# A change to a kernel

A Trainium2 kernel in raw Bass. Each change is traced through the code before it is run; then its result is given, and at the end why.

## The inputs

From the reference program:

~~~python
kernel_name = 'mk_adj_resnorm_d2_adj_r2_2b2326'
~~~

The reference program's inputs, by name, type and shape:

~~~text
x: float32 [32, 256, 128]
adj: float32 [256, 256]
L0_gnn_Wg0: float32 [128, 128]
L0_gnn_bg0: float32 [128]
L0_gnn_Wg1: float32 [128, 128]
L0_gnn_bg1: float32 [128]
L0_gnn_Wih: float32 [4, 512, 128]
L0_gnn_Whh: float32 [4, 512, 128]
L0_gnn_bih: float32 [4, 512]
L0_gnn_bhh: float32 [4, 512]
L1_gnn_W_lin: float32 [128, 128]
L1_gnn_W_val: float32 [128, 128]
L1_gnn_a: float32 [4, 32]
L1_gnn_W_out: float32 [128, 128]
L1_gnn_src: int32 [256]
L1_gnn_dst: int32 [256]
~~~

## The kernel

This version passes the check below. Parts that the changes do not touch are left out, as marked.

~~~python
from contextlib import ExitStack
import concourse.bass as bass
from concourse import mybir
F32 = mybir.dt.float32
F32R = mybir.dt.float32r
I32 = mybir.dt.int32
ALU = mybir.AluOpType
ACT = mybir.ActivationFunctionType
AX_X = mybir.AxisListType.X
P = 128
BIG = 1e30
GATE_I, GATE_G, GATE_F, GATE_O = range(4)
GATE_ROW = {GATE_I: 0, GATE_F: 1, GATE_G: 2, GATE_O: 3}
# ... lines 14 to 29 left out
    for n, st in enumerate(steps):
# ... lines 31 to 40 left out
def build(nc, x, adjT, adj, layers, WihT, WhhT, bih, bhh, linear, heads, src, ends, out):
    NK = x.shape[0]
    B = 2 * NK
    JT = x.shape[3]
    T = JT * P
    D = x.shape[4]
    SK = WihT.shape[1]
    G4 = 4 * D
    E = src.shape[1]
    ET = E // P
    NH = heads.shape[1]
    DH = D // NH
    BH = B * NH
    assert (D, T, E, BH, SK) == (P, 2 * P, 2 * P, P, 4)
    PB = 2 * T
    HB = B // 2
    HPAD = 4 * NH
    SLOPE, EPS_LN, EPS_LOG = 0.2, 1e-5, 1e-8
    JW = {1: [32] * 8, 2: [32] * 4, 3: [28, 28, 29], 4: [32, 32]}
    STEPS = lstm_steps(T, SK, JW)
# ... lines 61 to 63 left out
    stacks = {k: ExitStack() for k in ("all", "weights", "first", "lstm", "edges", "graph", "rows")}
    def sb(stack, name, shape, dt=F32):
        return stacks[stack].enter_context(nc.sbuf_tensor(name, shape, dt))
# ... lines 67 to 74 stand in the diff
    bias_hh = sb("all", "bias_hh", [P, SK, 4])
    bias_gate = sb("all", "bias_gate", [P, SK, 4])
    ident = sb("all", "ident", [P, P])
# ... lines 78 to 84 stand in the diff
    log_adj = sb("all", "log_adj", [P, ET])
    eps_ln = sb("all", "eps_ln", [P, 1])
    hT_hi = sb("all", "hT_hi", [P, T, B], F32R)
    hT_lo = sb("all", "hT_lo", [P, T, B], F32R)
# ... lines 89 to 96 left out
    picked = sb("weights", "picked", [P, T])
    wl_hi = sb("weights", "wl_hi", [P, 2, SK, G4], F32R)
# ... lines 99 to 106 stand in the diff
    adjT_raw = sb("first", "adjT_raw", [P, JT, T])
    layers_raw = sb("first", "layers_raw", [P, 4, D])
    wl_raw = sb("first", "wl_raw", [P, 2, SK, G4])
    x_hi = [sb("first", f"x_hi{i}", [P, 2, JT, D], F32R) for i in range(2)]
# ... lines 111 to 118 stand in the diff
    iota_ci = sb("first", "iota_ci", [P, JT], I32)
    ends_i = sb("first", "ends_i", [P, E], I32)
    ends_ci = sb("first", "ends_ci", [P, ET, 2], I32)
    key_row = sb("first", "key_row", [P, E])
    key_col = sb("first", "key_col", [P, ET])
    less = sb("first", "less", [P, ET, E])
    rank = sb("first", "rank", [P, ET])
# ... lines 126 to 133 left out
    values = sb("edges", "values", [P, NK, 2 * ET, D])
    x1 = sb("edges", "x1", [P, NK, 2 * JT, D])
    attn = sb("edges", "attn", [P, B, ET, NH])
    stat = [sb("edges", f"stat{i}", [P, 2 * JT, 6]) for i in range(2)]
    mv = [sb("edges", f"mv{i}", [P, 2 * JT, 2]) for i in range(2)]
    head_at = [sb("edges", f"head_at{i}", [P, 2, 2, HPAD + BH], F32R) for i in range(2)]
# ... lines 140 to 142 left out
    std = [sb("edges", f"std{i}", [P, 2 * JT]) for i in range(2)]
    rstd = [sb("edges", f"rstd{i}", [P, 2 * JT]) for i in range(2)]
    shift = [sb("edges", f"shift{i}", [P, 2 * JT]) for i in range(2)]
    hsum = [sb("graph", f"hsum{i}", [P, 2, T]) for i in range(2)]
# ... lines 147 to 154 stand in the diff
    lr_lo = [sb("graph", f"lr_lo{i}", [P, 2, E], F32R) for i in range(2)]
    stacks["graph"].close()
    run_f = sb("rows", "run_f", [P, E])
    run_b = sb("rows", "run_b", [P, E])
    top = sb("rows", "top", [P, E])
    ex = sb("rows", "ex", [P, E])
    den = sb("rows", "den", [P, E])
# ... lines 162 to 171 stand in the diff
    ps = stacks["all"].enter_context(nc.psum_tensor("ps", [P, 8, 512], F32))
    ps_z = [ps[:, i, :] for i in range(2)]
    ps_h1 = [ps[:, 2 + i, :] for i in range(2)]
    ps_u = [ps[:, 4 + i, :] for i in range(2)]
    ps_h2 = [ps[:, 6 + i, :] for i in range(2)]
    ps_gv = [ps[:, 2 * i:2 * i + 2, :] for i in range(2)]
    ps_t = ps[:, 4, :]
    ps_q = ps[:, 5, :]
    ps_v = ps[:, 6, :]
    ps_s = ps[:, 7, 0:E]
    ps_y = [ps[:, i, :] for i in range(2)]
    ps_o = [ps[:, 2 + i, :] for i in range(2)]
    def sem(name):
        return stacks["all"].enter_context(nc.semaphore(name))
    first_in, small_in, wl_in, ends_in = (sem(s) for s in ("first_in", "small_in", "wl_in", "ends_in"))
    x_in = [sem("x_in0"), sem("x_in1")]
    out_done = [sem("out_done0"), sem("out_done1")]
    consts, iotas, ones_ready = sem("consts"), sem("iotas"), sem("ones_ready")
# ... lines 190 to 196 stand in the diff
    head_ready, log_ready, bias_ready = sem("head_ready"), sem("log_ready"), sem("bias_ready")
    graph_dve, graph_pe = sem("graph_dve"), sem("graph_pe")
    gate_ps = [sem(f"gate_ps{g}") for g in range(4)]
    gate_sb = [sem(f"gate_sb{g}") for g in range(4)]
    in_gate, keep_gate, c_ready, tanh_ready = (sem(s) for s in ("in_gate", "keep_gate", "c_ready", "tanh_ready"))
# ... lines 202 to 213 stand in the diff
        if isinstance(value, int) and value <= 0:
            return
        eng.wait_ge(s, value)
    def every_other(j, par):
        return 16 * (j // 2 + 1) if isinstance(j, int) else j * 8 + (16 - 8 * par)
    def stages(eng, n, last, head, body, ahead=0):
        for i in range(head):
            body(i, i % 2)
        stop = n - ahead - (n - ahead - head) % 2
        with eng.Fori(head, stop - 1, 2) as i:
            body(i, head % 2)
            body(i + 1, (head + 1) % 2)
        for i in range(stop, n + last):
            body(i, i % 2)
    def valid(j, n=NK):
        return not isinstance(j, int) or 0 <= j < n
# ... lines 230 to 236 left out
    def lstm_loop(eng, step, before=None, after=None):
# ... lines 238 to 298 left out
        for par in range(2):
            sp.wait_ge(out_done[par], 16 * NK // 2)
    @block.gpsimd
    def _(pool):
# ... lines 303 to 325 left out
        def link(ins):
            keys[0] += 1
            ins.then_inc(pool_prep, 1)
            pool.wait_ge(pool_prep, keys[0])
# ... lines 330 to 342 left out
        def h_low(n, st, par, w0=None):
# ... lines 344 to 347 left out
            if s < p - 1:
                last = nc.gpsimd.tensor_tensor(flat(h_rec_lo[slot], nw), o, flat(h_rec_hi[slot], nw).bitcast(F32), ALU.subtract)
            else:
                his, los = halves(windows(hT_hi, p), w0, nw, s), halves(windows(hT_lo, p), w0, nw, s)
                for h in range(2):
                    last = nc.gpsimd.tensor_tensor(los[h], o[:, h, :].rearrange("f (w b) -> f w b", b=HB),
                                                   his[h].bitcast(F32), ALU.subtract)
            last.then_inc(h_split, 1)
        lstm_loop(pool, h_low)
        def hsum_make(j, par):
            ge(pool, t_ps, j - 1)
            hi = hT_hi[:, :, bass.ds(j * 2, 2)].rearrange("f t b -> f b t").bitcast(F32)
            lo = hT_lo[:, :, bass.ds(j * 2, 2)].rearrange("f t b -> f b t").bitcast(F32)
            nc.gpsimd.tensor_tensor(hsum[par][:, :, :], hi, lo, ALU.add).then_inc(hs_ready, 1)
# ... lines 362 to 392 stand in the diff
        def first(i, par):
            if valid(i):
                act.wait_ge(x_in[par], every_other(i, par))
                ge(act, z_ps, i - 1)
                nc.scalar.copy(x_hi[par][:, :, :, :], xs[par][:, :, :, :]).then_inc(x_high, 1)
            if valid(i - 1):
                act.wait_ge(z_ps, i)
# ... lines 400 to 406 stand in the diff
            if valid(i - 4):
                act.wait_ge(h2_ps, i - 3)
                nc.scalar.activation(hT_hi[:, :, bass.ds((i - 4) * 2, 2)].rearrange("f t b -> f b t"),
                                     ps_h2[par].rearrange("f (b t) -> f b t", b=2), ACT.Relu).then_inc(h2_high, 1)
        stages(act, NK, 4, 6, first)
        def gates(n, st, par, w0=None):
            p, s, nw, slot, f = st["p"], st["s"], st["nw"], st["slot"], st["full"]
            for g in range(4):
                if g == GATE_F and s == 0:
                    continue
                act.wait_ge(gate_ps[g], (f if g == GATE_F else n) + 1)
                ge(act, h_split if g == GATE_O else c_ready, n - 1)
                r = GATE_ROW[g]
                nc.scalar.activation(flat(gate[g][par], nw), ps[:, 2 * g:2 * g + 2, 0:nw * HB], GATE_FUNC[g],
                                     bias=bias_gate[:, p - 1, r:r + 1]).then_inc(gate_sb[g], 1)
# ... lines 422 to 445 left out
        for n in range(N1 + 2 * N2, NS):
            gates(n, STEPS[n], n % 2)
# ... lines 448 to 513 stand in the diff
        def first(i, par):
            if valid(i - 1):
# ... lines 516 to 525 stand in the diff
                                        u_hi[1 - par][:, :, :, :].rearrange("p b j d -> p (b j d)").bitcast(F32),
                                        ALU.subtract).then_inc(u_split, 1)
            if valid(i - 4):
                dve.wait_ge(h2_high, i - 3)
                b2 = bass.ds((i - 4) * 2, 2)
                nc.vector.scalar_tensor_tensor(out=hT_lo[:, :, b2].rearrange("f t b -> f b t"),
                                               in0=ps_h2[par].rearrange("f (b t) -> f b t", b=2), scalar=0.0,
                                               in1=hT_hi[:, :, b2].rearrange("f t b -> f b t").bitcast(F32),
                                               op0=ALU.max, op1=ALU.subtract).then_inc(h2_split, 1)
        stages(dve, NK, 4, 6, first)
        count = [0]
        def link(ins):
            count[0] += 1
            ins.then_inc(graph_dve, 1)
            dve.wait_ge(graph_dve, count[0])
# ... lines 541 to 547 left out
        def set_up(n):
# ... lines 549 to 571 left out
            if n == ENDS_STEP + 4:
                for j in range(ET):
                    link(nc.vector.tensor_scalar(scatter[:, j, :], iota_row[:, :], ends_sc[:, j, 0:1], None, ALU.is_equal))
# ... lines 575 to 582 stand in the diff
        def update(n, st, par, w0=None):
            p, s, nw, slot, f = st["p"], st["s"], st["nw"], st["slot"], st["full"]
# ... lines 585 to 587 left out
            dve.wait_ge(gate_sb[GATE_I], n + 1)
            dve.wait_ge(gate_sb[GATE_G], n + 1)
            if s == 0:
                nc.vector.tensor_tensor(c, gi, gg, ALU.mult).then_inc(c_ready, 1)
            else:
                nc.vector.tensor_tensor(gg, gi, gg, ALU.mult).then_inc(in_gate, 1)
                dve.wait_ge(gate_sb[GATE_F], f + 1)
                nc.vector.tensor_tensor(gf, gf, c, ALU.mult).then_inc(keep_gate, 1)
                dve.wait_ge(in_gate, f + 1)
                dve.wait_ge(keep_gate, f + 1)
                nc.vector.tensor_tensor(c, gg, gf, ALU.add).then_inc(c_ready, 1)
            dve.wait_ge(tanh_ready, n + 1)
            dve.wait_ge(gate_sb[GATE_O], n + 1)
            nc.vector.tensor_tensor(go, go, flat(tanh_c[par], nw), ALU.mult).then_inc(h_ready, 1)
# ... lines 602 to 608 left out
        lstm_loop(dve, update, after=set_up)
        for par in range(2):
            link(nc.vector.memset(head_at[par][:, :, :, :].bitcast(F32), 0.0))
        def graph(i, par):
            if valid(i):
                dve.wait_ge(t_ps, i + 1)
                dve.wait_ge(x_in[par], every_other(i, par) + 16 * NK // 2)
# ... lines 616 to 655 stand in the diff
                dve.wait_ge(log_ready, 1)
                dve.wait_ge(consts, 1)
                for j in range(ET):
                    link(nc.vector.tensor_scalar(log_diag[:, j, :], ident[:, :], log_adj[:, j:j + 1], None, ALU.mult))
# ... lines 660 to 666 stand in the diff
            ins.then_inc(soft_dve, 1)
            dve.wait_ge(soft_dve, soft[0])
        dve.wait_ge(s_ps, NK)
# ... lines 670 to 683 left out
        for j in range(ET):
            chain(nc.vector.tensor_copy(attn[:, :, j, :], ps_t[:, j * BH:(j + 1) * BH].rearrange("p (b h) -> p b h", h=NH)))
        assert soft[0] == SOFT_ATTN
# ... lines 687 to 732 stand in the diff
            return nc.tensor.matmul(out_, lhsT, rhs, start=start, stop=stop, skip_group_check=True)
        pe.wait_ge(ones_ready, 1)
        pe.wait_ge(dve_prep, 1)
        terms = [(part, j) for part in (adjT_hi, adjT_lo) for j in range(JT)]
        for n, (part, j) in enumerate(terms):
# ... lines 738 to 747 left out
        def first(i, par):
            if valid(i):
                pe.wait_ge(x_split, i + 1)
                ge(pe, z_split, i - 1)
                adj_product(ps_z[par], x_hi[par], x_lo[par]).then_inc(z_ps, 1)
# ... lines 753 to 782 stand in the diff
            if n == ENDS_STEP:
                pe.wait_ge(graph_dve, GRAPH_ORDER)
                pe.wait_ge(gate_sb[GATE_F], STEPS[n]["full"])
# ... lines 786 to 800 left out
        def gates(n, st, par, w0=None):
            p, s, nw, slot, f = st["p"], st["s"], st["nw"], st["slot"], st["full"]
            w0 = st["w0"] if w0 is None else w0
            x_parts = {"hi": halves(windows(hT_hi, p), w0, nw, s), "lo": halves(windows(hT_lo, p), w0, nw, s)}
# ... lines 805 to 827 stand in the diff
            ge(pe, y_ready, j)
            for b in range(2):
                for t in range(JT):
                    c = (b * JT + t) * P
# ... lines 832 to 845 stand in the diff
            if valid(i + 1):
                rows_of(i + 1, 1 - par)
            if isinstance(i, int) and i == 6:
                pe.wait_ge(log_ready, 2)
# ... lines 850 to 910 stand in the diff
    import numpy as np
    import concourse.bacc as bacc
# ... lines 913 to 923 left out
    Bn, T, D = x.shape
    a = arr(L1_gnn_a)
    NH, DH = a.shape
# ... lines 927 to 929 left out
    JT = T // P
# ... lines 931 to 951 left out
~~~

## The check

Each version is built for the chip and then run in the instruction-level simulator with its race detector on. The run must end, and the outputs must be finite and agree with the reference within bounds. A version can fail by a data race, a semaphore race, a deadlock, NaN or inf, wrong values, a read of memory that it has not written, or a refusal by the build. The simulator fills memory that was never written with NaN and refuses most reads of bytes that still belong to an earlier tile.

## Change 1, to the kernel above

~~~diff
--- before.py
+++ after.py
@@ -67,8 +67,8 @@
     xs = [sb("all", f"xs{i}", [P, 2, JT, D]) for i in range(2)]
     ones = sb("all", "ones", [P, P], F32R)
     lin_raw = sb("all", "lin_raw", [P, 3, D])
-    lin_hi = sb("all", "lin_hi", [P, 3, D], F32R)
-    lin_lo = sb("all", "lin_lo", [P, 3, D], F32R)
+    lin_hi = sb("all", "lin_hi", [P, D], F32R)
+    lin_lo = sb("all", "lin_lo", [P, D], F32R)
     head_raw = sb("all", "head_raw", [P, NH])
     head_pad = sb("all", "head_pad", [P, 2, HPAD + NH], F32R)
     bias_ih = sb("all", "bias_ih", [P, SK, 4])
@@ -78,7 +78,7 @@
     iota_row = sb("all", "iota_row", [P, T])
     iota_col = sb("all", "iota_col", [P, JT])
     gather = sb("all", "gather", [P, JT, 2, E], F32R)
-    scatter = sb("all", "scatter", [P, ET, T], F32R)
+    scatter = sb("all", "scatter", [P, ET, T])
     same = sb("all", "same", [P, E + 1])
     pen = sb("all", "pen", [P, E + 1])
     adj_edge = sb("all", "adj_edge", [P, ET])
@@ -99,8 +99,8 @@
     wl_lo = sb("weights", "wl_lo", [P, 2, SK, G4], F32R)
     adjT_hi = sb("first", "adjT_hi", [P, JT, T], F32R)
     adjT_lo = sb("first", "adjT_lo", [P, JT, T], F32R)
-    wg_hi = [sb("first", f"wg{i}_hi", [P, D], F32R) for i in range(2)]
-    wg_lo = [sb("first", f"wg{i}_lo", [P, D], F32R) for i in range(2)]
+    wg_hi = sb("first", "wg_hi", [P, D], F32R)
+    wg_lo = sb("first", "wg_lo", [P, D], F32R)
     bias0 = sb("first", "bias0", [P, D], F32R)
     bias1 = sb("first", "bias1", [P, D], F32R)
     degree = sb("first", "degree", [P, 2, T], F32R)
@@ -111,8 +111,7 @@
     x_lo = [sb("first", f"x_lo{i}", [P, 2, JT, D], F32R) for i in range(2)]
     z_hi = [sb("first", f"z_hi{i}", [P, PB], F32R) for i in range(2)]
     z_lo = [sb("first", f"z_lo{i}", [P, PB], F32R) for i in range(2)]
-    h1_hi = [sb("first", f"h1_hi{i}", [P, PB], F32R) for i in range(2)]
-    h1_lo = [sb("first", f"h1_lo{i}", [P, PB], F32R) for i in range(2)]
+    h1 = [sb("first", f"h1_{i}", [P, PB]) for i in range(2)]
     u_hi = [sb("first", f"u_hi{i}", [P, 2, JT, D], F32R) for i in range(2)]
     u_lo = [sb("first", f"u_lo{i}", [P, 2, JT, D], F32R) for i in range(2)]
     iota_i = sb("first", "iota_i", [P, T], I32)
@@ -147,8 +146,9 @@
     y = [sb("graph", f"y{i}", [P, 2 * JT, D]) for i in range(2)]
     x1_hi = [sb("graph", f"x1_hi{i}", [P, 2 * JT, D], F32R) for i in range(2)]
     x1_lo = [sb("graph", f"x1_lo{i}", [P, 2 * JT, D], F32R) for i in range(2)]
-    gv_hi = [sb("graph", f"gv_hi{i}", [P, 2, 2, E], F32R) for i in range(2)]
-    gv_lo = [sb("graph", f"gv_lo{i}", [P, 2, 2, E], F32R) for i in range(2)]
+    both_hi = [sb("graph", f"both_hi{i}", [P, 2, E], F32R) for i in range(2)]
+    both_lo = [sb("graph", f"both_lo{i}", [P, 2, E], F32R) for i in range(2)]
+    dst_x = [sb("graph", f"dst_x{i}", [P, 2, E]) for i in range(2)]
     qs = [sb("graph", f"qs{i}", [P, 2, E]) for i in range(2)]
     lr = [sb("graph", f"lr{i}", [P, 2, E]) for i in range(2)]
     lr_hi = [sb("graph", f"lr_hi{i}", [P, 2, E], F32R) for i in range(2)]
@@ -162,10 +162,7 @@
     rden = sb("rows", "rden", [P, E])
     weight = sb("rows", "weight", [P, E])
     vs = [sb("rows", f"vs{i}", [P, 2 * ET, D]) for i in range(2)]
-    vs_hi = [sb("rows", f"vs_hi{i}", [P, 2 * ET, D], F32R) for i in range(2)]
-    vs_lo = [sb("rows", f"vs_lo{i}", [P, 2 * ET, D], F32R) for i in range(2)]
-    yt_hi = [sb("rows", f"yt_hi{i}", [P, 2, T], F32R) for i in range(2)]
-    yt_lo = [sb("rows", f"yt_lo{i}", [P, 2, T], F32R) for i in range(2)]
+    yt = [sb("rows", f"yt{i}", [P, 2, T]) for i in range(2)]
     res = [sb("rows", f"res{i}", [P, 2 * JT, D]) for i in range(2)]
     stacks["rows"].close()
     stacks["edges"].close()
@@ -190,7 +187,7 @@
     act_prep, dve_prep, pe_prep, pool_prep = (sem(s) for s in ("act_prep", "dve_prep", "pe_prep", "pool_prep"))
     x_high, x_split = sem("x_high"), sem("x_split")
     z_ps, z_high, z_split = sem("z_ps"), sem("z_high"), sem("z_split")
-    h1_ps, h1_high, h1_split = sem("h1_ps"), sem("h1_high"), sem("h1_split")
+    h1_ps, h1_ready = sem("h1_ps"), sem("h1_ready")
     u_ps, u_high, u_split = sem("u_ps"), sem("u_high"), sem("u_split")
     h2_ps, h2_high, h2_split = sem("h2_ps"), sem("h2_high"), sem("h2_split")
     wl_high, wl_split = sem("wl_high"), sem("wl_split")
@@ -202,12 +199,12 @@
     h_ready, h_high, h_split = sem("h_ready"), sem("h_high"), sem("h_split")
     hs_ready, t_ps, y_ready, stats_ready, mv_ready = (sem(s) for s in ("hs_ready", "t_ps", "y_ready", "stats_ready", "mv_ready"))
     std_ready, rstd_ready, x1_ready, x1_high, x1_split = (sem(s) for s in ("std_ready", "rstd_ready", "x1_ready", "x1_high", "x1_split"))
-    gv_ps, gv_high, gv_split = sem("gv_ps"), sem("gv_high"), sem("gv_split")
+    gv_ps, both_high, dst_ready, both_split = (sem(s) for s in ("gv_ps", "both_high", "dst_ready", "both_split"))
     q_ps, q_ready, lr_ready, lr_high, lr_split = (sem(s) for s in ("q_ps", "q_ready", "lr_ready", "lr_high", "lr_split"))
     v_ps, v_ready, s_ps = sem("v_ps"), sem("v_ready"), sem("s_ps")
     soft_dve, soft_act, soft_pe = sem("soft_dve"), sem("soft_act"), sem("soft_pe")
-    vs_ready, vs_high, vs_split = sem("vs_ready"), sem("vs_high"), sem("vs_split")
-    yt_ps, yt_high, yt_split = sem("yt_ps"), sem("yt_high"), sem("yt_split")
+    vs_ready = sem("vs_ready")
+    yt_ps, yt_ready = sem("yt_ps"), sem("yt_ready")
     o_ps, z_ready, zstats_ready, zmv_ready = (sem(s) for s in ("o_ps", "z_ready", "zstats_ready", "zmv_ready"))
     zstd_ready, zrstd_ready, zshift_ready, res_ready = (sem(s) for s in ("zstd_ready", "zrstd_ready", "zshift_ready", "res_ready"))
     def ge(eng, s, value):
@@ -362,31 +359,23 @@
         def graph(i, par):
             if valid(i + 2):
                 hsum_make(i + 2, par)
-            if valid(i - 6):
-                pool.wait_ge(lr_high, i - 5)
-                nc.gpsimd.tensor_tensor(lr_lo[par][:, :, :], lr[par][:, :, :],
-                                        lr_hi[par][:, :, :].bitcast(F32), ALU.subtract).then_inc(lr_split, 1)
-            if valid(i - 1):
-                pool.wait_ge(x1_high, i)
-                nc.gpsimd.tensor_tensor(x1_lo[1 - par][:, :, :], x1[:, bass.ds(i - 1, 1)].rearrange("p k g d -> p (k g) d"),
-                                        x1_hi[1 - par][:, :, :].bitcast(F32), ALU.subtract).then_inc(x1_split, 1)
+            if valid(i - 2):
+                pool.wait_ge(x1_high, i - 1)
+                nc.gpsimd.tensor_tensor(x1_lo[par][:, :, :], x1[:, bass.ds(i - 2, 1)].rearrange("p k g d -> p (k g) d"),
+                                        x1_hi[par][:, :, :].bitcast(F32), ALU.subtract).then_inc(x1_split, 1)
+            if valid(i - 7):
+                pool.wait_ge(lr_high, i - 6)
+                nc.gpsimd.tensor_tensor(lr_lo[1 - par][:, :, :], lr[1 - par][:, :, :],
+                                        lr_hi[1 - par][:, :, :].bitcast(F32), ALU.subtract).then_inc(lr_split, 1)
         pool.wait_ge(h_split, NS)
         hsum_make(0, 0)
         hsum_make(1, 1)
-        stages(pool, NK, 6, 8, graph, ahead=2)
-        def rows(j, par):
-            pool.wait_ge(vs_high, j + 1)
-            nc.gpsimd.tensor_tensor(vs_lo[par][:, :, :], vs[par][:, :, :], vs_hi[par][:, :, :].bitcast(F32),
-                                    ALU.subtract).then_inc(vs_split, 1)
-        with pool.Fori(0, NK - 1, 2) as j:
-            rows(j, 0)
-            rows(j + 1, 1)
+        stages(pool, NK, 7, 8, graph, ahead=2)
     @block.scalar
     def _(act):
         act.wait_ge(first_in, 32)
         nc.scalar.copy(adjT_hi[:, :, :], adjT_raw[:, :, :]).then_inc(act_prep, 1)
-        for i in range(2):
-            nc.scalar.copy(wg_hi[i][:, :], layers_raw[:, i, :]).then_inc(act_prep, 1)
+        nc.scalar.copy(wg_hi[:, :], layers_raw[:, 0, :]).then_inc(act_prep, 1)
         act.wait_ge(pe_prep, 1)
         for b in range(2):
             nc.scalar.copy(degree[:, b, :], ps_h2[0][:, 0:T]).then_inc(act_prep, 1)
@@ -400,7 +389,7 @@
                 nc.scalar.copy(z_hi[1 - par][:, :], ps_z[1 - par]).then_inc(z_high, 1)
             if valid(i - 2):
                 act.wait_ge(h1_ps, i - 1)
-                nc.scalar.activation(h1_hi[par][:, :], ps_h1[par], ACT.Relu).then_inc(h1_high, 1)
+                nc.scalar.activation(h1[par][:, :], ps_h1[par], ACT.Relu).then_inc(h1_ready, 1)
             if valid(i - 3):
                 act.wait_ge(u_ps, i - 2)
                 nc.scalar.copy(u_hi[1 - par][:, :, :, :].rearrange("p b j d -> p (b j d)"), ps_u[1 - par]).then_inc(u_high, 1)
@@ -448,66 +437,62 @@
         act.wait_ge(graph_dve, GRAPH_DVE)
         nc.scalar.activation(log_adj[:, :], adj_edge[:, :], ACT.Ln).then_inc(log_ready, 1)
         def graph(i, par):
-            if valid(i - 3):
-                act.wait_ge(gv_ps, i - 2)
-                ge(act, v_ps, i - 4)
-                nc.scalar.copy(gv_hi[1 - par][:, :, :, :].rearrange("p b g e -> p b (g e)"), ps_gv[1 - par]).then_inc(gv_high, 1)
+            if valid(i - 2):
+                act.wait_ge(x1_ready, i - 1)
+                ge(act, gv_ps, i - 3)
+                nc.scalar.copy(x1_hi[par][:, :, :], x1[:, bass.ds(i - 2, 1)].rearrange("p k g d -> p (k g) d")).then_inc(x1_high, 1)
+            if valid(i - 4):
+                act.wait_ge(gv_ps, i - 3)
+                ge(act, v_ps, i - 5)
+                nc.scalar.copy(both_hi[par][:, :, :], ps_gv[par][:, :, 0:E]).then_inc(both_high, 1)
+                nc.scalar.copy(dst_x[par][:, :, :], ps_gv[par][:, :, E:2 * E]).then_inc(dst_ready, 1)
             if valid(i - 6):
-                act.wait_ge(lr_ready, i - 5)
-                ge(act, s_ps, i - 7)
-                nc.scalar.copy(lr_hi[par][:, :, :], lr[par][:, :, :]).then_inc(lr_high, 1)
-            if valid(i - 5):
-                act.wait_ge(q_ps, i - 4)
-                ge(act, lr_ready, i - 6)
-                nc.scalar.copy(qs[1 - par][:, :, :].rearrange("p b e -> p (b e)"), ps_q).then_inc(q_ready, 1)
-                act.wait_ge(v_ps, i - 4)
-                nc.scalar.copy(values[:, bass.ds(i - 5, 1)].rearrange("p k g d -> p (k g d)"), ps_v).then_inc(v_ready, 1)
+                act.wait_ge(q_ps, i - 5)
+                ge(act, lr_ready, i - 7)
+                nc.scalar.copy(qs[par][:, :, :].rearrange("p b e -> p (b e)"), ps_q).then_inc(q_ready, 1)
+                act.wait_ge(v_ps, i - 5)
+                nc.scalar.copy(values[:, bass.ds(i - 6, 1)].rearrange("p k g d -> p (k g d)"), ps_v).then_inc(v_ready, 1)
+            if valid(i - 7):
+                act.wait_ge(lr_ready, i - 6)
+                ge(act, s_ps, i - 8)
+                nc.scalar.copy(lr_hi[1 - par][:, :, :], lr[1 - par][:, :, :]).then_inc(lr_high, 1)
             if valid(i):
                 act.wait_ge(mv_ready, i + 1)
                 nc.scalar.activation(std[par][:, :], mv[par][:, :, 1], ACT.Sqrt, bias=eps_ln[:, :]).then_inc(std_ready, 1)
-            if valid(i - 1):
-                act.wait_ge(x1_ready, i)
-                ge(act, gv_ps, i - 2)
-                nc.scalar.copy(x1_hi[1 - par][:, :, :], x1[:, bass.ds(i - 1, 1)].rearrange("p k g d -> p (k g) d")).then_inc(x1_high, 1)
-        stages(act, NK, 6, 8, graph)
+        stages(act, NK, 7, 10, graph)
         act.wait_ge(soft_dve, SOFT_SHIFTED)
         nc.scalar.activation(ex[:, :], top[:, :], ACT.Exp).then_inc(soft_act, 1)
         def rows(i, par):
-            if valid(i - 3):
-                act.wait_ge(yt_ps, i - 2)
-                ge(act, o_ps, i - 4)
-                nc.scalar.copy(yt_hi[1 - par][:, :, :].rearrange("p b t -> p (b t)"), ps_y[1 - par]).then_inc(yt_high, 1)
-            if valid(i - 1):
-                act.wait_ge(vs_ready, i)
-                ge(act, yt_ps, i - 2)
-                nc.scalar.copy(vs_hi[1 - par][:, :, :], vs[1 - par][:, :, :]).then_inc(vs_high, 1)
-            if valid(i - 7):
-                act.wait_ge(zshift_ready, i - 6)
-                if not isinstance(i, int) or i - 7 >= 2:
-                    act.wait_ge(out_done[1 - par], every_other(i - 9, 1 - par))
-                at = bass.ds(i - 7, 1)
+            if valid(i - 2):
+                act.wait_ge(yt_ps, i - 1)
+                ge(act, o_ps, i - 3)
+                nc.scalar.copy(yt[par][:, :, :].rearrange("p b t -> p (b t)"), ps_y[par]).then_inc(yt_ready, 1)
+            if valid(i - 6):
+                act.wait_ge(zshift_ready, i - 5)
+                if not isinstance(i, int) or i - 6 >= 2:
+                    act.wait_ge(out_done[par], every_other(i - 8, par))
+                at = bass.ds(i - 6, 1)
                 for g in range(2 * JT):
-                    last = nc.scalar.activation(res[1 - par][:, g, :], x1[:, at, g, :].rearrange("p k d -> p (k d)"), ACT.Identity,
-                                                bias=shift[1 - par][:, g:g + 1], scale=rstd[1 - par][:, g:g + 1])
+                    last = nc.scalar.activation(res[par][:, g, :], x1[:, at, g, :].rearrange("p k d -> p (k d)"), ACT.Identity,
+                                                bias=shift[par][:, g:g + 1], scale=rstd[par][:, g:g + 1])
                 last.then_inc(res_ready, 1)
-            if valid(i - 5):
-                act.wait_ge(zmv_ready, i - 4)
-                nc.scalar.activation(std[1 - par][:, :], mv[1 - par][:, :, 1], ACT.Sqrt, bias=eps_ln[:, :]).then_inc(zstd_ready, 1)
-        stages(act, NK, 7, 10, rows)
+            if valid(i - 4):
+                act.wait_ge(zmv_ready, i - 3)
+                nc.scalar.activation(std[par][:, :], mv[par][:, :, 1], ACT.Sqrt, bias=eps_ln[:, :]).then_inc(zstd_ready, 1)
+        stages(act, NK, 6, 8, rows)
     @block.vector
     def _(dve):
         nc.vector.memset(ones[:, :].bitcast(F32), 1.0).then_inc(ones_ready, 1)
         nc.vector.memset(eps_ln[:, :], EPS_LN)
-        dve.wait_ge(act_prep, 3)
+        dve.wait_ge(act_prep, 2)
         nc.vector.tensor_tensor(adjT_lo[:, :, :], adjT_raw[:, :, :], adjT_hi[:, :, :].bitcast(F32), ALU.subtract).then_inc(dve_prep, 1)
-        for i in range(2):
-            nc.vector.tensor_tensor(wg_lo[i][:, :], layers_raw[:, i, :], wg_hi[i][:, :].bitcast(F32), ALU.subtract).then_inc(dve_prep, 1)
+        nc.vector.tensor_tensor(wg_lo[:, :], layers_raw[:, 0, :], wg_hi[:, :].bitcast(F32), ALU.subtract).then_inc(dve_prep, 1)
         nc.vector.tensor_copy(bias0[:, :], layers_raw[:, 2, :]).then_inc(dve_prep, 1)
         nc.vector.tensor_copy(bias1[:, :], layers_raw[:, 3, :]).then_inc(dve_prep, 1)
-        dve.wait_ge(dve_prep, 5)
+        dve.wait_ge(dve_prep, 4)
         nc.vector.tensor_tensor(bias0[64:65, :], layers_raw[64:65, 2, :], bias0[64:65, :].bitcast(F32), ALU.subtract).then_inc(dve_prep, 1)
         nc.vector.tensor_tensor(bias1[32:33, :], layers_raw[32:33, 3, :], bias1[32:33, :].bitcast(F32), ALU.subtract).then_inc(dve_prep, 1)
-        dve.wait_ge(act_prep, 5)
+        dve.wait_ge(act_prep, 4)
         for b in range(2):
             nc.vector.tensor_tensor(degree[32:64, b, :], ps_h2[0][32:64, 0:T], degree[32:64, b, :].bitcast(F32),
                                     ALU.subtract).then_inc(dve_prep, 1)
@@ -516,10 +501,6 @@
                 dve.wait_ge(z_high, i)
                 nc.vector.tensor_tensor(z_lo[1 - par][:, :], ps_z[1 - par], z_hi[1 - par][:, :].bitcast(F32),
                                         ALU.subtract).then_inc(z_split, 1)
-            if valid(i - 2):
-                dve.wait_ge(h1_high, i - 1)
-                nc.vector.scalar_tensor_tensor(out=h1_lo[par][:, :], in0=ps_h1[par], scalar=0.0, in1=h1_hi[par][:, :].bitcast(F32),
-                                               op0=ALU.max, op1=ALU.subtract).then_inc(h1_split, 1)
             if valid(i - 3):
                 dve.wait_ge(u_high, i - 2)
                 nc.vector.tensor_tensor(u_lo[1 - par][:, :, :, :].rearrange("p b j d -> p (b j d)"), ps_u[1 - par],
@@ -575,8 +556,8 @@
                 link(nc.vector.tensor_tensor(same[:, 1:E], ends_row[:, 0, 1:E], ends_row[:, 0, 0:E - 1], ALU.is_equal))
                 link(nc.vector.tensor_scalar(pen[:, :], same[:, :], BIG, -BIG, ALU.mult, ALU.add))
             if n == ENDS_STEP + 5:
-                link(nc.vector.tensor_copy(lin_hi[:, :, :], lin_raw[:, :, :]))
-                link(nc.vector.tensor_tensor(lin_lo[:, :, :], lin_raw[:, :, :], lin_hi[:, :, :].bitcast(F32), ALU.subtract))
+                link(nc.vector.tensor_copy(lin_hi[:, :], lin_raw[:, 0, :]))
+                link(nc.vector.tensor_tensor(lin_lo[:, :], lin_raw[:, 0, :], lin_hi[:, :].bitcast(F32), ALU.subtract))
                 link(nc.vector.memset(head_pad[:, :, :].bitcast(F32), 0.0))
                 link(nc.vector.tensor_copy(head_pad[:, 0, HPAD:], head_raw[:, :]))
                 link(nc.vector.tensor_tensor(head_pad[:, 1, HPAD:], head_raw[:, :], head_pad[:, 0, HPAD:].bitcast(F32), ALU.subtract))
@@ -616,40 +597,42 @@
                 ge(dve, x1_ready, i - 1)
                 nc.vector.tensor_tensor(y[par][:, :, :].rearrange("p g d -> p (g d)"), ps_t,
                                         xs[par][:, :, :, :].rearrange("p b j d -> p (b j d)"), ALU.add).then_inc(y_ready, 1)
-            if valid(i - 3):
-                dve.wait_ge(gv_high, i - 2)
-                nc.vector.tensor_tensor(gv_lo[1 - par][:, :, :, :].rearrange("p b g e -> p b (g e)"), ps_gv[1 - par],
-                                        gv_hi[1 - par][:, :, :, :].rearrange("p b g e -> p b (g e)").bitcast(F32),
-                                        ALU.subtract).then_inc(gv_split, 1)
+            if valid(i - 6):
+                dve.wait_ge(q_ready, i - 5)
+                ge(dve, lr_split, i - 7)
+                nc.vector.scalar_tensor_tensor(out=lr[par][:, :, :], in0=qs[par][:, :, :], scalar=SLOPE,
+                                               in1=qs[par][:, :, :], op0=ALU.mult, op1=ALU.max).then_inc(lr_ready, 1)
+            if valid(i - 1):
+                dve.wait_ge(std_ready, i)
+                nc.vector.reciprocal(rstd[1 - par][:, :], std[1 - par][:, :]).then_inc(rstd_ready, 1)
             if valid(i):
                 dve.wait_ge(y_ready, i + 1)
                 for g in range(2 * JT):
                     last = nc.vector.bn_stats(stat[par][:, g, :], y[par][:, g, :])
                 last.then_inc(stats_ready, 1)
-                dve.wait_ge(stats_ready, i + 1)
-            if valid(i - 1):
-                dve.wait_ge(std_ready, i)
-                nc.vector.reciprocal(rstd[1 - par][:, :], std[1 - par][:, :]).then_inc(rstd_ready, 1)
-            if valid(i):
-                for g in range(2 * JT):
-                    last = nc.vector.bn_aggr(mv[par][:, g, :], stat[par][:, g, :])
-                last.then_inc(mv_ready, 1)
             if valid(i - 1):
                 dve.wait_ge(rstd_ready, i)
+                if valid(i):
+                    dve.wait_ge(stats_ready, i + 1)
                 dst_rows = x1[:, bass.ds(i - 1, 1)].rearrange("p k g d -> p (k g) d")
                 for g in range(2 * JT):
                     last = nc.vector.tensor_scalar(dst_rows[:, g, :], y[1 - par][:, g, :], mv[1 - par][:, g, 0:1],
                                                    rstd[1 - par][:, g:g + 1], ALU.subtract, ALU.mult)
                 last.then_inc(x1_ready, 1)
-            if valid(i - 5):
-                dve.wait_ge(q_ready, i - 4)
-                ge(dve, lr_split, i - 6)
-                nc.vector.scalar_tensor_tensor(out=lr[1 - par][:, :, :], in0=qs[1 - par][:, :, :], scalar=SLOPE,
-                                               in1=qs[1 - par][:, :, :], op0=ALU.mult, op1=ALU.max).then_inc(lr_ready, 1)
-            if valid(i - 6):
-                ge(dve, s_ps, i - 7)
+            if valid(i):
+                if isinstance(i, int) and i == 0:
+                    dve.wait_ge(stats_ready, 1)
+                for g in range(2 * JT):
+                    last = nc.vector.bn_aggr(mv[par][:, g, :], stat[par][:, g, :])
+                last.then_inc(mv_ready, 1)
+            if valid(i - 4):
+                dve.wait_ge(both_high, i - 3)
+                nc.vector.tensor_tensor(both_lo[par][:, :, :], ps_gv[par][:, :, 0:E], both_hi[par][:, :, :].bitcast(F32),
+                                        ALU.subtract).then_inc(both_split, 1)
+            if valid(i - 7):
+                ge(dve, s_ps, i - 8)
                 for b in range(2):
-                    last = nc.vector.tensor_copy(head_at[par][:, b, :, bass.ds((i - 6) * (2 * NH) + b * NH, HPAD + NH)],
+                    last = nc.vector.tensor_copy(head_at[1 - par][:, b, :, bass.ds((i - 7) * (2 * NH) + b * NH, HPAD + NH)],
                                                  head_pad[:, :, :])
                 last.then_inc(head_ready, 1)
             if isinstance(i, int) and i == 4:
@@ -660,7 +643,7 @@
                 link(nc.vector.tensor_copy(log_diag_hi[:, :, :], log_diag[:, :, :]))
                 nc.vector.tensor_tensor(log_diag_lo[:, :, :], log_diag[:, :, :], log_diag_hi[:, :, :].bitcast(F32),
                                         ALU.subtract).then_inc(log_ready, 1)
-        stages(dve, NK, 6, 8, graph)
+        stages(dve, NK, 7, 10, graph)
         soft = [0]
         def chain(ins):
             soft[0] += 1
@@ -687,46 +670,42 @@
         dve.wait_ge(v_ready, NK)
         attn_k = attn[:, :, :, :].rearrange("p (k b) j h -> p k (b j h)", b=2)
         def rows(i, par):
+            if valid(i - 4):
+                dve.wait_ge(o_ps, i - 3)
+                z = x1[:, bass.ds(i - 4, 1)].rearrange("p k g d -> p (k g) d")
+                nc.vector.tensor_tensor(z.rearrange("p g d -> p (g d)"), ps_o[par], z.rearrange("p g d -> p (g d)"),
+                                        ALU.add).then_inc(z_ready, 1)
             if valid(i):
-                ge(dve, vs_split, i - 1)
+                ge(dve, yt_ps, i - 1)
                 nc.vector.tensor_tensor(vs[par][:, :, :].rearrange("p g (h d) -> p (g h) d", h=NH),
                                         values[:, bass.ds(i, 1)].rearrange("p k g (h d) -> p (k g h) d", h=NH),
                                         attn_k[:, bass.ds(i, 1), :].rearrange("p k g -> p (k g)").unsqueeze(2)
                                         .to_broadcast([P, 2 * ET * NH, DH]), ALU.mult).then_inc(vs_ready, 1)
-            if valid(i - 3):
-                dve.wait_ge(yt_high, i - 2)
-                nc.vector.tensor_tensor(yt_lo[1 - par][:, :, :].rearrange("p b t -> p (b t)"), ps_y[1 - par],
-                                        yt_hi[1 - par][:, :, :].rearrange("p b t -> p (b t)").bitcast(F32),
-                                        ALU.subtract).then_inc(yt_split, 1)
             if valid(i - 5):
-                dve.wait_ge(o_ps, i - 4)
-                at = bass.ds(i - 5, 1)
-                z = x1[:, at].rearrange("p k g d -> p (k g) d")
-                nc.vector.tensor_tensor(z.rearrange("p g d -> p (g d)"), ps_o[1 - par], z.rearrange("p g d -> p (g d)"),
-                                        ALU.add).then_inc(z_ready, 1)
-                dve.wait_ge(z_ready, i - 4)
-                ge(dve, zmv_ready, i - 6)
-            if valid(i - 6):
-                dve.wait_ge(zstd_ready, i - 5)
-                ge(dve, res_ready, i - 7)
-                nc.vector.reciprocal(rstd[par][:, :], std[par][:, :]).then_inc(zrstd_ready, 1)
+                dve.wait_ge(zstd_ready, i - 4)
+                if valid(i - 4):
+                    dve.wait_ge(z_ready, i - 3)
+                ge(dve, res_ready, i - 6)
+                nc.vector.reciprocal(rstd[1 - par][:, :], std[1 - par][:, :]).then_inc(zrstd_ready, 1)
+            if valid(i - 4):
+                if isinstance(i, int) and i == 4:
+                    dve.wait_ge(z_ready, 1)
+                for g in range(2 * JT):
+                    last = nc.vector.bn_stats(stat[par][:, g, :], z[:, g, :])
+                last.then_inc(zstats_ready, 1)
             if valid(i - 5):
-                for g in range(2 * JT):
-                    last = nc.vector.bn_stats(stat[1 - par][:, g, :], z[:, g, :])
-                last.then_inc(zstats_ready, 1)
-            if valid(i - 6):
-                dve.wait_ge(zrstd_ready, i - 5)
-                if valid(i - 5):
-                    dve.wait_ge(zstats_ready, i - 4)
-                nc.vector.scalar_tensor_tensor(out=shift[par][:, :], in0=mv[par][:, :, 0], scalar=-1.0,
-                                               in1=rstd[par][:, :], op0=ALU.mult, op1=ALU.mult).then_inc(zshift_ready, 1)
-            if valid(i - 5):
-                if isinstance(i, int) and i == 5:
+                dve.wait_ge(zrstd_ready, i - 4)
+                if valid(i - 4):
+                    dve.wait_ge(zstats_ready, i - 3)
+                nc.vector.scalar_tensor_tensor(out=shift[1 - par][:, :], in0=mv[1 - par][:, :, 0], scalar=-1.0,
+                                               in1=rstd[1 - par][:, :], op0=ALU.mult, op1=ALU.mult).then_inc(zshift_ready, 1)
+            if valid(i - 4):
+                if isinstance(i, int) and i == 4:
                     dve.wait_ge(zstats_ready, 1)
                 for g in range(2 * JT):
-                    last = nc.vector.bn_aggr(mv[1 - par][:, g, :], stat[1 - par][:, g, :])
+                    last = nc.vector.bn_aggr(mv[par][:, g, :], stat[par][:, g, :])
                 last.then_inc(zmv_ready, 1)
-        stages(dve, NK, 6, 10, rows)
+        stages(dve, NK, 5, 8, rows)
     @block.tensor
     def _(pe):
         def mm(out_, lhsT, rhs, start, stop):
@@ -753,30 +732,28 @@
             if valid(i - 1):
                 pe.wait_ge(z_split, i)
                 if isinstance(i, int) and i == 1:
-                    pe.wait_ge(dve_prep, 9)
-                ge(pe, h1_split, i - 2)
+                    pe.wait_ge(dve_prep, 8)
+                ge(pe, h1_ready, i - 2)
                 acc = ps_h1[1 - par]
-                mm(acc, wg_hi[0][:, :], z_hi[1 - par][:, :], True, False)
-                mm(acc, wg_hi[0][:, :], z_lo[1 - par][:, :], False, False)
-                mm(acc, wg_lo[0][:, :], z_hi[1 - par][:, :], False, False)
+                mm(acc, wg_hi[:, :], z_hi[1 - par][:, :], True, False)
+                mm(acc, wg_hi[:, :], z_lo[1 - par][:, :], False, False)
+                mm(acc, wg_lo[:, :], z_hi[1 - par][:, :], False, False)
                 mm(acc, bias0[:, :], degree[:, :, :].rearrange("p b t -> p (b t)"), False, True).then_inc(h1_ps, 1)
             if valid(i - 2):
-                pe.wait_ge(h1_split, i - 1)
+                pe.wait_ge(h1_ready, i - 1)
                 ge(pe, u_split, i - 3)
                 acc = ps_u[par]
                 mm(acc, ones[:, :], bias1[:, :].unsqueeze(1).to_broadcast([P, 2 * JT, D]), True, False)
                 for g in range(4):
                     c = slice(g * P, (g + 1) * P)
-                    mm(acc[:, c], h1_hi[par][:, c], wg_hi[1][:, :], False, False)
-                    mm(acc[:, c], h1_hi[par][:, c], wg_lo[1][:, :], False, False)
-                    last = mm(acc[:, c], h1_lo[par][:, c], wg_hi[1][:, :], False, g == 3)
+                    last = mm(acc[:, c], h1[par][:, c], layers_raw[:, 1, :], False, g == 3)
                 last.then_inc(u_ps, 1)
             if valid(i - 3):
                 pe.wait_ge(u_split, i - 2)
                 ge(pe, h2_split, i - 4)
                 adj_product(ps_h2[1 - par], u_hi[1 - par], u_lo[1 - par]).then_inc(h2_ps, 1)
         stages(pe, NK, 3, 6, first)
-        for s in (z_split, h1_split, u_split, h2_split):
+        for s in (z_split, h1_ready, u_split, h2_split):
             pe.wait_ge(s, NK)
         pe.wait_ge(wl_split, NK)
         def set_up(n):
@@ -805,23 +782,24 @@
             h_parts = {"hi": [h_rec_hi[slot][:, h, 0:nw * HB] for h in range(2)],
                        "lo": [h_rec_lo[slot][:, h, 0:nw * HB] for h in range(2)]}
             ge(pe, h_split, st["need_x"])
-            waited = False
-            for g in range(4):
-                if g == GATE_F and s == 0:
-                    continue
-                ge(pe, gate_sb[g], f if g == GATE_F else n)
-                r = GATE_ROW[g]
-                c = slice(r * D, (r + 1) * D)
-                products = [(0, wl_hi, x_parts["hi"]), (0, wl_hi, x_parts["lo"]), (0, wl_lo, x_parts["hi"])]
-                if s > 0:
-                    products += [(1, wl_hi, h_parts["hi"]), (1, wl_hi, h_parts["lo"]), (1, wl_lo, h_parts["hi"])]
-                for k, (kind, w, parts) in enumerate(products):
-                    if kind == 1 and not waited:
-                        pe.wait_ge(h_split, st["need_h"])
-                        waited = True
-                    for h in range(2):
-                        last = mm(ps[:, 2 * g + h, 0:nw * HB], w[:, kind, p - 1, c], parts[h], k == 0, k == len(products) - 1)
-                last.then_inc(gate_ps[g], 1)
+            for kind, parts in ((0, x_parts), (1, h_parts)):
+                if kind == 1:
+                    if s == 0:
+                        continue
+                    pe.wait_ge(h_split, st["need_h"])
+                for g in range(4):
+                    if g == GATE_F and s == 0:
+                        continue
+                    if kind == 0:
+                        ge(pe, gate_sb[g], f if g == GATE_F else n)
+                    c = slice(GATE_ROW[g] * D, (GATE_ROW[g] + 1) * D)
+                    last_kind = kind == (s > 0)
+                    for k, (w, part) in enumerate(((wl_hi, "hi"), (wl_hi, "lo"), (wl_lo, "hi"))):
+                        for h in range(2):
+                            last = mm(ps[:, 2 * g + h, 0:nw * HB], w[:, kind, p - 1, c], parts[part][h],
+                                      kind == 0 and k == 0, last_kind and k == 2)
+                    if last_kind:
+                        last.then_inc(gate_ps[g], 1)
         lstm_loop(pe, gates, before=set_up)
         def rows_of(j, par):
             pe.wait_ge(hs_ready, j + 1)
@@ -832,14 +810,15 @@
                     last = nc.tensor.transpose(ps_t[:, c:c + P], hsum[par][:, b, t * P:(t + 1) * P], ident[:, :])
             last.then_inc(t_ps, 1)
         def graph(i, par):
-            if valid(i - 2):
-                pe.wait_ge(x1_split, i - 1)
-                ge(pe, gv_split, i - 3)
+            if valid(i - 3):
+                pe.wait_ge(x1_split, i - 2)
+                ge(pe, dst_ready, i - 4)
+                ge(pe, both_split, i - 4)
                 for b in range(2):
                     n = 0
-                    for part in (x1_hi[par], x1_lo[par]):
+                    for part in (x1_hi[1 - par], x1_lo[1 - par]):
                         for j in range(JT):
-                            last = mm(ps_gv[par][:, b, :], part[:, b * JT + j, :], gather[:, j, :, :].rearrange("p g e -> p (g e)"),
+                            last = mm(ps_gv[1 - par][:, b, :], part[:, b * JT + j, :], gather[:, j, :, :].rearrange("p g e -> p (g e)"),
                                       n == 0, n == 2 * JT - 1)
                             n += 1
                 last.then_inc(gv_ps, 1)
@@ -850,61 +829,54 @@
                 for j in range(ET):
                     for part in (log_diag_hi, log_diag_lo):
                         mm(ps_s[:, j * P:(j + 1) * P], ones[:, :], part[:, j, :], j == 0 and part is log_diag_hi, False)
-            if valid(i - 7):
-                pe.wait_ge(lr_split, i - 6)
-                pe.wait_ge(head_ready, i - 6)
+            if valid(i - 8):
+                pe.wait_ge(lr_split, i - 7)
+                pe.wait_ge(head_ready, i - 7)
                 for b in range(2):
-                    for part, rhs in ((0, lr_hi[1 - par]), (1, lr_hi[1 - par]), (0, lr_lo[1 - par])):
-                        last = mm(ps_s, head_at[1 - par][:, b, part, HPAD:], rhs[:, b, :], False,
-                                  isinstance(i, int) and i - 7 == NK - 1 and b == 1 and rhs is lr_lo[1 - par])
+                    for part, rhs in ((0, lr_hi[par]), (1, lr_hi[par]), (0, lr_lo[par])):
+                        last = mm(ps_s, head_at[par][:, b, part, HPAD:], rhs[:, b, :], False,
+                                  isinstance(i, int) and i - 8 == NK - 1 and b == 1 and rhs is lr_lo[par])
                 last.then_inc(s_ps, 1)
-            if valid(i - 4):
-                pe.wait_ge(gv_split, i - 3)
-                ge(pe, q_ready, i - 4)
-                hi, lo = gv_hi[par], gv_lo[par]
-                mm(ps_q, lin_hi[:, 0, :], hi[:, :, 0, :], True, False)
-                mm(ps_q, lin_hi[:, 0, :], lo[:, :, 0, :], False, False)
-                mm(ps_q, lin_lo[:, 0, :], hi[:, :, 0, :], False, True).then_inc(q_ps, 1)
-                ge(pe, v_ready, i - 4)
+            if valid(i - 5):
+                pe.wait_ge(both_split, i - 4)
+                ge(pe, q_ready, i - 5)
+                hi, lo = both_hi[1 - par], both_lo[1 - par]
+                mm(ps_q, lin_hi[:, :], hi[:, :, :], True, False)
+                mm(ps_q, lin_hi[:, :], lo[:, :, :], False, False)
+                mm(ps_q, lin_lo[:, :], hi[:, :, :], False, True).then_inc(q_ps, 1)
+                pe.wait_ge(dst_ready, i - 4)
+                ge(pe, v_ready, i - 5)
                 for b in range(2):
                     for j in range(ET):
-                        v = ps_v[:, (b * ET + j) * D:(b * ET + j + 1) * D]
-                        e = slice(j * P, (j + 1) * P)
-                        mm(v, hi[:, b, 1, e], lin_hi[:, 1, :], True, False)
-                        mm(v, hi[:, b, 1, e], lin_lo[:, 1, :], False, False)
-                        last = mm(v, lo[:, b, 1, e], lin_hi[:, 1, :], False, True)
+                        last = mm(ps_v[:, (b * ET + j) * D:(b * ET + j + 1) * D], dst_x[1 - par][:, b, j * P:(j + 1) * P],
+                                  lin_raw[:, 1, :], True, True)
                 last.then_inc(v_ps, 1)
         for g in range(4):
             pe.wait_ge(gate_sb[g], STEPS[-1]["full"] + 1 if g == GATE_F else NS)
         rows_of(0, 0)
-        stages(pe, NK, 7, 8, graph, ahead=1)
+        stages(pe, NK, 8, 10, graph, ahead=1)
         pe.wait_ge(soft_dve, SOFT_WEIGHT)
         for j in range(ET):
             last = nc.tensor.transpose(ps_t[:, j * P:(j + 1) * P], weight[:, j * P:(j + 1) * P], ident[:, :])
         last.then_inc(soft_pe, 1)
         def rows(i, par):
-            if valid(i - 2):
-                pe.wait_ge(vs_split, i - 1)
-                ge(pe, yt_split, i - 3)
+            if valid(i - 1):
+                pe.wait_ge(vs_ready, i)
+                ge(pe, yt_ready, i - 2)
                 for b in range(2):
-                    n = 0
-                    for part in (vs_hi[par], vs_lo[par]):
-                        for j in range(ET):
-                            last = mm(ps_y[par][:, b * T:(b + 1) * T], part[:, b * ET + j, :], scatter[:, j, :], n == 0, n == 2 * ET - 1)
-                            n += 1
+                    for j in range(ET):
+                        last = mm(ps_y[1 - par][:, b * T:(b + 1) * T], vs[1 - par][:, b * ET + j, :], scatter[:, j, :],
+                                  j == 0, j == ET - 1)
                 last.then_inc(yt_ps, 1)
-            if valid(i - 4):
-                pe.wait_ge(yt_split, i - 3)
-                ge(pe, z_ready, i - 5)
+            if valid(i - 3):
+                pe.wait_ge(yt_ready, i - 2)
+                ge(pe, z_ready, i - 4)
                 for b in range(2):
-                    for j in range(JT):
-                        o = ps_o[par][:, (b * JT + j) * D:(b * JT + j + 1) * D]
-                        t = slice(j * P, (j + 1) * P)
-                        mm(o, yt_hi[par][:, b, t], lin_hi[:, 2, :], True, False)
-                        mm(o, yt_hi[par][:, b, t], lin_lo[:, 2, :], False, False)
-                        last = mm(o, yt_lo[par][:, b, t], lin_hi[:, 2, :], False, True)
+                    for t in range(JT):
+                        g = b * JT + t
+                        last = mm(ps_o[1 - par][:, g * D:(g + 1) * D], yt[1 - par][:, b, t * P:(t + 1) * P], lin_raw[:, 2, :], True, True)
                 last.then_inc(o_ps, 1)
-        stages(pe, NK, 4, 8, rows)
+        stages(pe, NK, 3, 6, rows)
     stacks["all"].close()
 def kernel(x, adj, L0_gnn_Wg0, L0_gnn_bg0, L0_gnn_Wg1, L0_gnn_bg1, L0_gnn_Wih, L0_gnn_Whh, L0_gnn_bih, L0_gnn_bhh,
            L1_gnn_W_lin, L1_gnn_W_val, L1_gnn_a, L1_gnn_W_out, L1_gnn_src, L1_gnn_dst):
~~~

### Trace

1. The hunks, in diff order.
- SBUF: `lin_hi/lo` shrink to `[P, D]`; `scatter` becomes F32; `wg_hi/lo` become single; `h1_hi/lo` become F32 `h1`; `gv_hi/lo` become `both_hi/lo` plus F32 `dst_x`; `vs_hi/lo` go; `yt_hi/lo` become F32 `yt`.
- Semaphores: `h1_ready`, `both_high`, `dst_ready`, `both_split`, `yt_ready` replace the high/split pairs.
- Pool: x1_lo moves to index i-2, lr_lo to i-7; the rows loop goes.
- ACT: one `wg` copy; `h1`; graph and rows re-staggered; two copies out of `ps_gv` (banks 0-3).
- DVE: prep counts; no h1_lo; lin split; graph and rows re-ordered.
- PE: F32 products for u, v, y, o; gates loop split by kind; graph and rows re-staggered.

2. Preparation counts. ACT increments `act_prep` once for adjT, once for wg, twice for degree: 2 and 4, as waited. DVE: adjT_lo, wg_lo, bias0, bias1 give 4; two row corrections give 6; two degree corrections give 8. `pe.wait_ge(dve_prep, 8)` agrees. PE now reads `layers_raw[:, 1, :]`: ACT waited `first_in` 32 before reading the same tensor, and PE follows it through `z_split` and `h1_ready`. The order is carried.

3. First stage, i=6. ACT writes `h1[0]` for index 4; PE read index 2 there. ACT had waited `u_ps` ≥ 3 at i=5 for u_hi index 2, so the read is over. PE overwrites `ps_h1[1-par]` with index 5 after `h1_ready` ≥ 4, so index 3 is read. DVE no longer reads ps_h1, so dropping `h1_split` loses nothing. Bias1 opens the u bank over all columns and the F32 products accumulate onto it: one opener per bank. Closed.

4. Gates. The x products run for every gate first, then the h products. Does an opener of one gate clear another's partial sum? Gate g uses banks 2g and 2g+1, and the Trainium skill's PSUM page limits the cleared region to the output's own bank. The opener is `kind == 0 and k == 0`; F is skipped at s=0 in both kinds. Each `gate_sb` waited on at step n comes from ACT's step n-1 or earlier, so waiting on all of them before `h_split` adds no cycle. `gate_ps[g]` rises once, at the last kind. Closed.

5. Loop bounds. B·NH = 128 gives NK·NH = 64, and the passing rows loop with head 10 fits NK=16. ACT and DVE graph: Fori 10,12,14, then 16..22. PE with ahead=1: stop = 14, Fori 10,12, then 14..23. Pool: Fori 8,10,12, then 14..22. The last indices are 22-7=15 and 23-8=15. All pieces end on index 15. Head 10 exceeds the largest lag.

6. Graph, the DVE statistics, i=10. y waits `x1_ready` ≥ 9, so `y[0]` index 8 is consumed. The reciprocal of index 9 waits `std_ready` 10. bn_stats(10) writes `stat[0]`; bn_aggr(8) finished, since ACT's std(9) followed bn_aggr(9). The x1 rows wait `rstd_ready` 10 and, in the same branch, `stats_ready` 11, which serves the later bn_aggr(10). At i=0 that branch is skipped, and `dve.wait_ge(stats_ready, 1)` covers it. At i=16 `valid(i)` is false, so no impossible count is asked. `mv[0]` was last read by x1(8), finished by the `x1_ready` wait. Closed.

7. Graph, operand buffers, i=10. ACT x1_hi(8) waits `gv_ps` ≥ 7, so gv(6) has read the buffer; Pool follows `x1_high`. qs(4) waits `lr_ready` ≥ 3, so lr(2) is done. lr(4) waits `lr_split` ≥ 3. lr_hi(3) waits `s_ps` ≥ 2, so index 1 is read. head_at(3) has the same bound, and its window moves by 4·NH = HPAD per reuse, so the zeros cover the old columns. `both_hi` and `dst_x` (6) wait `v_ps` ≥ 5, so index 4 is read. Closed.

8. Graph, cycles. PE's gv(i-3) needs DVE iteration i-1, which needs `t_ps` from PE iteration i-2. DVE's lr(i-6) needs ACT iteration i, which needs gv(i-4) and q(i-6) from PE iteration i-1. ACT's std(i) stands last, and DVE consumes it one iteration later. No edge closes a cycle.

9. Graph, `ps_gv`, i=4, par 0, index 0. The lines are:
`nc.scalar.copy(both_hi[par]..., ps_gv[par][:, :, 0:E]).then_inc(both_high, 1)`
`nc.scalar.copy(dst_x[par]..., ps_gv[par][:, :, E:2 * E]).then_inc(dst_ready, 1)`
DVE has `dve.wait_ge(both_high, i - 3)` and then reads `ps_gv[par][:, :, 0:E]`. `ps_gv[0]` is banks 0 and 1, each 512 columns, E=256: the first half of each bank is "both", the second half "dst". The count 1 of `both_high` rises after ACT's first copy. At i=4, where `valid(i - 6)` is false, it releases the DVE subtraction on banks 0 and 1 while ACT begins its second copy from the same two banks on all 128 partitions. Does anything order these two? At i=4 and i=5 DVE waits only on `both_high` here; ACT's second copy waits on nothing new. `dst_ready` is waited by PE alone. So for indices 0 and 1 they are unordered, and likely concurrent.

10. Do two reads matter? The Trainium skill's PSUM page says two engines on one bank and quadrant collide, ScalarE read against VectorE read included, even at disjoint columns, and that colliding reads return wrong data. The old code made one ACT copy of the whole pair and released DVE after it, so this overlap is new. Whether the simulator's detector counts a read against a read is not printed; the check does name bank conflicts.

11. The PE side of those banks: gv(i-3) waits both `dst_ready` and `both_split` at i-4, so index i-5 is fully read before the overwrite. That edge is sound and leaves step 9 untouched.

12. v: `lin_raw` and `dst_x` are both F32; each `ps_v` slice is a single opened and closed product, so a later opener clears bits, not data. `lin_raw` reached SBUF before DVE's lin_hi copy, which precedes the `both_split` that PE waits on. ACT writes `dst_x`, and `dst_ready` is waited.

13. Rows, i=8. vs(8) waits `yt_ps` ≥ 7, so index 6 is read. yt(6) waits `o_ps` ≥ 5, so index 4 is read. rstd and shift (3) wait `res_ready` ≥ 2, so index 1 is done. bn_stats(4) needs `z_ready` 5, waited in the reciprocal branch; at i=4 the special wait serves. bn_aggr(4) overwrites `mv[0]`, read by shift(2) at i=7; `zstats_ready` ≥ 5 belongs to a later instruction of the strict FIFO VectorE, so that read is over. res(2) waits `out_done[0]` at 8·0+16 = 16, the store of index 0. Removing the Pool rows loop removes `vs_high` and `vs_split` with every printed wait on them. Closed.

14. Forecast. Counts, buffer reuse, operands and cycles all close. The one open place is step 9: ACT's `dst_x` copy and DVE's `both_lo` subtraction share PSUM banks with no order. A bank conflict is the most likely first failure. The doubt is whether two reads are reported; if they are not, the version should pass.

Verdict before the run: it fails with a data race (chance of passing: 45 in 100).

### Result

The version failed with a data race.

~~~text
PsumBankConflict: PSUM bank conflict (core 0): DVE READ(ps) and the earlier Activation READ(ps) both use PSUM bank 0, partitions 0-31, and nothing orders them: the earlier instruction is Activation instruction #242 and engine DVE is only synchronized with Activation instructions through #241.
Prior Instruction I-1024 : ACT TensorCopy out=[dt.float32@dst_x0_set:[[512, 128], [1, 512]]] in=[dt.float32@ps_set+256:[[4096, 128], [512, 2], [1, 256]]]  update:S[dst_ready]++1
Current Instruction I-2075 : DVE TensorTensor wait:S[both_high]>=1 out=[dt.float32r@both_lo0_set:[[512, 128], [1, 512]]] in=[dt.float32@ps_set:[[4096, 128], [512, 2], [1, 256]], dt.float32@both_hi0_set:[[512, 128], [1, 512]]] op=AluOpType.subtract  update:S[both_split]++1
~~~

## Trying a fix

Step 9 found it. Activation #242 is the `dst_x` copy, update `dst_ready`; DVE, released by `both_high` >= 1, is synchronized only through #241, the `both_hi` copy. Both read bank 0 of `ps`. The repair makes the `both_lo` subtraction wait for `dst_ready` of its own index.

~~~diff
--- before.py
+++ after.py
@@ -628,4 +628,5 @@
             if valid(i - 4):
                 dve.wait_ge(both_high, i - 3)
+                dve.wait_ge(dst_ready, i - 3)
                 nc.vector.tensor_tensor(both_lo[par][:, :, :], ps_gv[par][:, :, 0:E], both_hi[par][:, :, :].bitcast(F32),
                                         ALU.subtract).then_inc(both_split, 1)
~~~

For index i-4, `dst_ready` reaches i-3 when the second copy ends, so both ACT reads precede the subtraction. ACT cannot reach that pair's next copies before PE has refilled it, and PE waits for `both_split`. The new edge closes no cycle: the `dst_x` copy directly follows the `both_hi` copy and waits for nothing of its own. The remaining risk is a later fault in the re-staggered loops, or the accuracy of the changed products, which the first stop hid. Chance of passing: 84 in 100.

The patched version passed the check.

The run confirms that the added `dst_ready` wait suffices in the simulator; the patched version was not run on a chip. It cures the fault: the subtraction follows both copies. It gives up only the `both_lo` subtraction's overlap with the `dst_x` copy, which was the fault, and keeps the split. The retained `both_high` wait is now spare, since the same engine raises `dst_ready` later; replacing it at the same line is another place to mend, untested.

## Why change 1 failed

The rule, from the message and the Trainium skill's PSUM page alike: two engines on one bank and quadrant need an order, reads against reads included. Before the change one copy took the whole pair into `gv_hi`, and `gv_high` released DVE after ACT's only read.

A chip would be harmed if the two reads overlap: the page measured ScalarE-read with VectorE-read raising `PSUM_COLLISION`, with mostly wrong data. This kernel on a chip: not run.

The trace in hindsight. Step 9 decided it, and its pair is the one in the message. Step 10 left open whether "the simulator's detector counts a read against a read"; the result settles that it does. Step 11 holds: `dst_ready` and `both_split` guard PE's overwrite and do not order the two reads. Step 5's NK=16 rests on the passing loop bounds and not on a printed shape, and the verdict does not depend on it. The trace named no second fault, and the patched version shows none under the check. Step 10 is wrong that "the check does name bank conflicts": the printed check lists a data race and other failures and never names a bank conflict; the message of the run does.

To carry over. When one PSUM evacuation is split into two copies on one engine, check that another engine's access to a bank and quadrant is ordered against every copy that touches that bank and quadrant, for instance by a wait on the last such copy, even if both sides only read and their columns are disjoint.
